# A change to a kernel

A Trainium2 kernel in raw Bass. Each change is traced through the code before it is run; then its result is given, and at the end why.

## The inputs

The reference program's inputs, by name, type and shape:

~~~text
L0_attn_x: float32 [4, 1024, 128]
L0_attn_Wqkv: float32 [128, 384]
L0_attn_Wo: float32 [128, 128]
L0_attn_conv_w: float32 [128, 7]
L0_ffn_gate_W: float32 [128, 8]
L0_ffn_W1: float32 [8, 128, 64]
L0_ffn_b1: float32 [8, 64]
L0_ffn_W2: float32 [8, 64, 128]
L0_ffn_b2: float32 [8, 128]
L0_ffn_Ws1: float32 [128, 64]
L0_ffn_bs1: float32 [64]
L0_ffn_Ws2: float32 [64, 128]
L0_ffn_bs2: float32 [128]
L0_ffn_route_scale: float32 []
~~~

## The kernel

This version passes the check below. Parts that the changes do not touch are left out, as marked.

~~~python
from contextlib import ExitStack
import numpy as np
import concourse.bass as bass
from concourse import mybir
F32 = mybir.dt.float32
BF16 = mybir.dt.bfloat16
ALU = mybir.AluOpType
ACT = mybir.ActivationFunctionType
AX_X = mybir.AxisListType.X
P = 128
HEADS = 8
HD = P // HEADS
# ... lines 13 to 15 left out
T = 1024
NT = T // P
HALF = 512
TPH = HALF // P
EPS = 1e-5
# ... lines 21 to 38 left out
FILL_FRONT = 5
FILL_X3, FILL_C4, FILL_LOGITS = 10, 4, 8
CH = 5
N_DMA = 16
# ... lines 43 to 47 left out
N_PRODUCTS = (4, 8, 11)
N_SOFTMAX_STEPS = 5
N_FIRST_STEPS = 4
N_SUMS, N_SIDE = 4, 2
N_FRONT = 3
# ... lines 53 to 58 stand in the diff
    return b * per_batch + n
def filled(b, use, half):
    return upto(b, N_PSA_FULL, PSA_AHEAD + 2 * use + half + 1)
def psF_bank(u, use):
    return upto(u, N_FRONT + N_HIDDEN, use) % 2
def freed(b, use, half):
    return upto(b, N_PSA_FREE, PSA_AHEAD + 2 * (use - (use > PSA_SCORES_T)) + half + 1)
class Chain:
    def __init__(self, sem, per_batch):
        self.sem, self.per_batch = sem, per_batch
    def start(self, eng, b):
        self.eng, self.b, self.n = eng, b, 0
    def __call__(self, ins):
        self.n += 1
        ins.then_inc(self.sem, 1)
        self.eng.wait_ge(self.sem, upto(self.b, self.per_batch, self.n))
    def done(self):
        assert self.n == self.per_batch, (self.n, self.per_batch)
def block_kernel(nc, x, Wqkv, Wo, conv_w, gate_W, W1, b1, W2, b2, Ws1, bs1, Ws2, bs2, route_scale, out):
    B = x.shape[0]
    x_tok = x.rearrange("b (j p) c -> b p j c", p=P)
    out_tok = out.rearrange("b (j p) c -> b p j c", p=P)
    with ExitStack() as ctx:
        def sb(name, shape, dt=F32):
            return ctx.enter_context(nc.sbuf_tensor(name, shape, dt))
        def psum(name, shape, dt=F32):
            return ctx.enter_context(nc.psum_tensor(name, shape, dt))
        def sem(name):
            return ctx.enter_context(nc.semaphore(name))
# ... lines 88 to 96 left out
        gate_sel = sb("gate_sel", [24, 4, P], BF16)
        table_load = sb("table_load", [P, 1])
        neg_half = sb("neg_half", [P, NT])
# ... lines 100 to 109 left out
        x_res = sb("x_res", [P, NT, P])
        xn = sb("xn", [P, NT, P])
        x2 = sb("x2", [P, NT, P])
        xn3 = sb("xn3", [P, NT, P])
# ... lines 114 to 116 left out
        mv = sb("mv", [P, NT, 2])
        neg_mean = sb("neg_mean", [P, 3, NT])
        var1, rstd1, nmr1 = sb("var1", [P, NT]), sb("rstd1", [P, NT]), sb("nmr1", [P, NT])
        ss2, var2, rstd2 = sb("ss2", [P, NT]), sb("var2", [P, NT]), sb("rstd2", [P, NT])
        ss3, var3, rstd3, nmr3 = sb("ss3", [P, NT]), sb("var3", [P, NT]), sb("rstd3", [P, NT]), sb("nmr3", [P, NT])
# ... lines 122 to 139 left out
        tapT = [sb(f"tapT{i}", [P, T]) for i in range(3)]
# ... lines 141 to 143 left out
        low_terms = space[:, n_terms:n_terms + T].rearrange("p (j c) -> p j c", c=P)
        hT = space[:, n_terms + T:n_terms + 2 * T]
        scoresT = space[:, 7 * T:8 * T]
        assert n_terms + 2 * T <= 8 * T
        x3T = sb("x3T", [P, T])
# ... lines 149 to 154 stand in the diff
        hid = sb("hid", [P, CH, T])
        y_out = sb("y_out", [P, NT, P])
        psA = psum("psA", [P, 2, HALF])
        psG = psum("psG", [P, 2, HALF])
        psH = psum("psH", [P, HALF])
        psY = psum("psY", [P, HALF])
        psF = psum("psF", [P, 2, HALF])
        wqkv_ld, conv_ld, wo_ld, ffn_ld = sem("wqkv_ld"), sem("conv_ld"), sem("wo_ld"), sem("ffn_ld")
        x_in_ld, x_res_ld, out_stored = sem("x_in_ld"), sem("x_res_ld"), [sem(f"out_stored{h}") for h in range(2)]
        pool_set, zeros_set, consts_ready = sem("pool_set"), sem("zeros_set"), sem("consts_ready")
        ident_ready = sem("ident_ready")
        w_zeroed, w_means, w_centred = sem("w_zeroed"), sem("w_means"), sem("w_centred")
        stats1 = sem("stats1")
        bn_done = sem("bn_done")
        first_step, first_var = sem("first_step"), sem("first_var")
        first_rstd, first_normed = sem("first_rstd"), sem("first_normed")
        ln1_ready, ln2_ready, ln3_ready, ln4_ready = sem("ln1_ready"), sem("ln2_ready"), sem("ln3_ready"), sem("ln4_ready")
        ln1_step, ln2_step, ln3_step, ln4_step = sem("ln1_step"), sem("ln2_step"), sem("ln3_step"), sem("ln4_step")
        xn_ready = sem("xn_ready")
        psA_full, psA_free, scores_read = sem("psA_full"), sem("psA_free"), sem("scores_read")
        k_feat, q_feat = sem("k_feat"), sem("q_feat")
        fk_ready, fq_ready = sem("fk_ready"), sem("fq_ready")
        kv_summed, kv_ready = sem("kv_summed"), sem("kv_ready")
        prod_ready, group_summed = sem("prod_ready"), sem("group_summed")
        logit_ready, prob_ready, softmax_step = sem("logit_ready"), sem("prob_ready"), sem("softmax_step")
        v_shifted, low_ready, low_used = sem("v_shifted"), sem("low_ready"), sem("low_used")
        terms_ready, terms_summed = sem("terms_ready"), sem("terms_summed")
        tap_scaled, sums_added, side_added = sem("tap_scaled"), sem("sums_added"), sem("side_added")
        first_ld, first_xn = [sem(f"first_ld{h}") for h in range(2)], [sem(f"first_xn{h}") for h in range(2)]
        first_turned, first_products, first_taps, first_added = sem("first_turned"), sem("first_products"), sem("first_taps"), sem("first_added")
        hT_ready, y_ready = sem("hT_ready"), sem("y_ready")
        ss2_ready, x2_ready, ss3_ready, xn3_ready = sem("ss2_ready"), sem("x2_ready"), sem("ss3_ready"), sem("xn3_ready")
        front_full, front_free = sem("front_full"), sem("front_free")
        hidden_full, hidden_free = sem("hidden_full"), sem("hidden_free")
# ... lines 189 to 196 stand in the diff
            return tile // TPH, bass.ts(tile % TPH, P)
        def first_bank(use, half):
            return {PSA_K: psA, PSA_Q: psF, PSA_V: psG, PSA_FK_TOK: psF}[use][:, half, :]
        def first_count(use, half):
            return 7 + half if use == PSA_V else 3 + 2 * half + (use == PSA_Q)
        def first_tap(tap):
            return (convT[0][:], tapT[0][:], tapT[1][:], tapT[2][:], gate_shared[:], x3T[:], hid[:, 0, :])[tap]
        def tap_home(b, tap):
            return (convT[b % 2], tapT[0], tapT[1], tapT[2], kexp, qexp, tapT[0])[tap][:]
        def product(eng, s, q, t0=0, t1=T):
            off = TERMS[SLOTS * q + s]
# ... lines 208 to 213 stand in the diff
            if u < 2 * B - 1:
                return psF[:, psF_bank(u, use), :]
            return psY[:] if use == C4 else psH[:]
        def last_chunk(u, c):
            return N_HIDDEN * (u - (2 * B - 2)) + c
        def hidden_bank(u, c):
            if u < 2 * B - 2:
                return psF[:, psF_bank(u, N_FRONT + c), :]
            return (psF[:, 0, :], psF[:, 1, :], psY[:], psA[:, 0, :])[LAST_BANKS[last_chunk(u, c)]]
        def attended(half):
            return psH[:] if half else psY[:]
        def outputs(u):
            if u < 2 * B - 3:
                return psG[:, 0, :] if u % 2 else psY[:]
            return psY[:] if u == 2 * B - 1 else psA[:, u % 2, :]
        def output_tile(u, n):
            return (psH if u == 2 * B - 1 and n >= TPH // 2 else outputs(u))[:, bass.ts(n, P)]
        def end_parts(u):
            return [range(0, TPH // 2), range(TPH // 2, TPH)] if u == 2 * B - 1 else [range(TPH)]
        def turned_gates(u):
            return (psG[0:24, 1, :] if u < 2 * B - 1 else psH[0:24, :]).bitcast(BF16)[:, 0:HALF]
        block = ctx.enter_context(nc.Block())
        @block.sync
        def _(sp):
            for half in range(2):
                tiles = slice(half * TPH, (half + 1) * TPH)
                sp.dma_start(x_in[:, tiles], x_tok[0][:, tiles]).then_inc(first_ld[half], 16)
# ... lines 241 to 243 left out
            sp.dma_start(x_res[:], x_tok[0]).then_inc(x_res_ld, 16)
# ... lines 245 to 264 left out
            def load_residual(b):
                sp.wait_ge(x2_ready, upto(b, NT, 0))
                sp.dma_start(x_res[:], x_tok[b]).then_inc(x_res_ld, 16)
# ... lines 268 to 275 left out
            def store(u):
                for part in end_parts(u):
                    sp.wait_ge(out_ready[u % 2], upto(u // 2, TPH, part[-1] + 1))
                    tiles = slice(u % 2 * TPH + part[0], u % 2 * TPH + part[-1] + 1)
                    sp.dma_start(out_tok[u // 2][:, tiles], y_out[:, tiles]).then_inc(out_stored[u % 2], 16)
# ... lines 281 to 292 left out
            for half in range(2):
                sp.wait_ge(out_stored[half], upto(B, N_DMA, half * N_DMA))
        N_FFN_LD = 16 * 12
        @block.gpsimd
        def _(pool):
# ... lines 298 to 323 left out
            def more_constants():
# ... lines 325 to 335 left out
                nc.gpsimd.memset(neg_half[0:1, 0:1], -0.5).then_inc(consts_ready, 1)
# ... lines 337 to 343 left out
            def first_conv(half):
                cols = bass.ts(half, HALF)
                for tap in range(1, TAPS):
# ... lines 347 to 349 left out
                    nc.gpsimd.tensor_tensor(convT[0][:, cols], convT[0][:, cols], first_tap(tap)[:, cols],
                                            ALU.add).then_inc(first_added, 1)
            def gate_constants():
# ... lines 353 to 358 left out
                nc.gpsimd.memset(neg_half[0:1, 0:1], -0.5).then_inc(consts_ready, 1)
            def rstd_of(var, src, scale, rstd, step, value, cols):
                nc.gpsimd.tensor_scalar(var[:, cols], src, scale, EPS, ALU.mult, ALU.add).then_inc(step, 1)
                pool.wait_ge(step, value)
                return nc.gpsimd.tensor_tensor(rstd[:, cols], var[:, cols], neg_half[:, cols], ALU.pow)
            def first_rstds():
                for half in range(2):
                    cols = slice(half * TPH, (half + 1) * TPH)
                    pool.wait_ge(first_var, half + 1)
                    nc.gpsimd.tensor_tensor(rstd1[:, cols], var1[:, cols], neg_half[:, cols],
                                            ALU.pow).then_inc(first_rstd, 1)
            def ln1(b):
# ... lines 371 to 374 left out
                rstd_of(var1, mv[:, :, 1], 1.0, rstd1, ln1_step, upto(b - 1, 2, 1), slice(0, NT)).then_inc(ln1_step, 1)
                pool.wait_ge(ln1_step, upto(b - 1, 2, 2))
                nc.gpsimd.tensor_tensor(nmr1[:], neg_mean[:, b % 3, :], rstd1[:], ALU.mult).then_inc(ln1_ready, 1)
            def add_tap(b, into, tap, added):
                nc.gpsimd.dma_start(tap_home(b, into), tap_home(b, tap), accum_op=ALU.add).then_inc(added, N_DMA)
# ... lines 380 to 383 left out
            def sum_taps_second(b):
                pool.wait_ge(tap_scaled, upto(b - 1, TAPS, 6))
                pool.wait_ge(sums_added, N_DMA * upto(b - 1, N_SUMS, 1))
                add_tap(b, 0, 4, sums_added)
                pool.wait_ge(side_added, N_DMA * upto(b - 1, N_SIDE, 1))
                add_tap(b, 2, 5, side_added)
            def sum_taps_third(b):
                pool.wait_ge(tap_scaled, upto(b - 1, TAPS, 7))
                pool.wait_ge(sums_added, N_DMA * upto(b - 1, N_SUMS, 2))
                add_tap(b, 0, 6, sums_added)
                pool.wait_ge(sums_added, N_DMA * upto(b - 1, N_SUMS, 3))
                pool.wait_ge(side_added, N_DMA * upto(b - 1, N_SIDE, 2))
                add_tap(b, 0, 2, sums_added)
            def ln2(u):
                pool.wait_ge(ss2_ready, u + 1)
                cols = slice(u % 2 * TPH, (u % 2 + 1) * TPH)
                rstd_of(var2, ss2[:, cols], 1.0 / P, rstd2, ln2_step, u + 1, cols).then_inc(ln2_ready, 1)
            def ln3(u):
                pool.wait_ge(ss3_ready, u + 1)
                cols = slice(u % 2 * TPH, (u % 2 + 1) * TPH)
                rstd_of(var3, ss3[:, cols], 1.0 / P, rstd3, ln3_step, upto(u, 2, 1), cols).then_inc(ln3_step, 1)
# ... lines 405 to 410 stand in the diff
                for i, part in enumerate(end_parts(u)):
                    pool.wait_ge(ss4_ready, u + 1 + i)
                    cols = slice(u % 2 * TPH + part[0], u % 2 * TPH + part[-1] + 1)
                    rstd_of(var4, ss4[:, cols], 1.0 / P, rstd4, ln4_step, u + 1 + i, cols).then_inc(ln4_ready, 1)
            def add_residual(u):
                tiles = slice(0, TPH)
                pool.wait_ge(out_scaled, u // 2 + 1)
                nc.gpsimd.tensor_tensor(y_out[:, tiles, :], y_out[:, tiles, :], x2[:, tiles, :],
                                        ALU.add).then_inc(out_ready[0], TPH)
# ... lines 420 to 424 left out
            for b in range(B + 1):
                attn, ffn, more = b < B, b >= 1, b < B - 1
                u0, u1 = 2 * b - 2, 2 * b - 1
                if ffn:
# ... lines 429 to 431 left out
                if attn and b:
                    sum_taps_second(b)
                if more:
                    ln1(b + 1)
                if ffn and attn:
                    ln3(u1)
                if attn and b:
                    sum_taps_third(b)
                if ffn and attn:
# ... lines 441 to 444 left out
                    first_conv(1)
                if attn:
                    ln2(2 * b)
                if more:
                    sum_taps_first(b + 1)
# ... lines 450 to 456 stand in the diff
        @block.scalar
        def _(act):
            def copy(dst, src):
                return nc.scalar.activation(dst, src, ACT.Copy)
            def evacuate(b, use, half, dst):
                act.wait_ge(psA_full, filled(b, use, half))
                copy(dst, psA[:, half, :]).then_inc(psA_free, 1)
            def normalise1(b, tiles=range(NT)):
                act.wait_ge(ln1_ready, upto(b - 1, 1, 1))
                act.wait_ge(psA_free, freed(b - 2, PSA_X, 1))
                for j in tiles:
                    nc.scalar.activation(xn[:, j, :], x_in[:, j, :], ACT.Identity, bias=nmr1[:, j:j + 1],
                                         scale=rstd1[:, j:j + 1]).then_inc(xn_ready, 1)
            def first_normalise():
                act.wait_ge(first_normed, 1)
                for j in range(TPH):
                    last = nc.scalar.activation(xn[:, j, :], x_in[:, j, :], ACT.Identity, bias=nmr1[:, j:j + 1],
                                                scale=rstd1[:, j:j + 1])
                last.then_inc(first_xn[0], 1)
# ... lines 476 to 478 left out
            def first_evacuations():
                for half in range(2):
                    first_evacuate(PSA_K, half, kT[:, PRE + half * HALF:PRE + (half + 1) * HALF])
                    first_evacuate(PSA_Q, half, qT[:, bass.ts(half, HALF)])
                for half in range(2):
                    first_evacuate(PSA_V, half, vT[:, VPRE + half * HALF:VPRE + (half + 1) * HALF])
# ... lines 485 to 492 left out
            def evacuate_x(b):
                if b >= 2:
                    act.wait_ge(y_ready, upto(b - 1, 2, 0))
# ... lines 496 to 506 left out
            def scale_taps(b, taps):
                for tap in taps:
# ... lines 509 to 518 left out
                    elif tap == 6:
                        act.wait_ge(sums_added, N_DMA * upto(b - 1, N_SUMS, 1))
                    nc.scalar.activation(tap_home(b, tap), vT[:, VPRE - tap:VPRE - tap + T], ACT.Copy,
                                         scale=cw[:, TAPS - 1 - tap:TAPS - tap]).then_inc(tap_scaled, 1)
            def key_parts(b):
                act.wait_ge(psA_free, freed(b - 1, PSA_Q, 1))
                if b >= 2:
                    act.wait_ge(sums_added, N_DMA * upto(b - 1, N_SUMS, 0))
# ... lines 527 to 551 left out
            def norm2(u):
                act.wait_ge(y_ready, u + 1)
                for n, j in enumerate(unit_tiles(u)):
                    last = nc.scalar.activation(squares[:, j, :], attended(u % 2)[:, bass.ts(n, P)], ACT.Square,
                                                accum_out=ss2[:, j:j + 1])
                last.then_inc(ss2_ready, 1)
            def norm3_squares(u):
                for n, j in enumerate(unit_tiles(u)):
                    act.wait_ge(x2_ready, upto(u, TPH, n + 1))
                    last = nc.scalar.activation(squares[:, j, :], x2_of(u)[:, j, :], ACT.Square,
                                                bias=neg_mean[:, u // 2 % 3, j:j + 1], accum_out=ss3[:, j:j + 1])
                last.then_inc(ss3_ready, 1)
            def normalise3(u):
                act.wait_ge(ln3_ready, u + 1)
                for j in unit_tiles(u):
                    last = nc.scalar.activation(xn3[:, j, :], x2_of(u)[:, j, :], ACT.Identity, bias=nmr3[:, j:j + 1],
                                                scale=rstd3[:, j:j + 1])
                last.then_inc(xn3_ready, 1)
# ... lines 570 to 580 left out
            def hidden(u, chunks):
                if u == 0:
                    act.wait_ge(ffn_ld, N_FFN_LD)
                for c in chunks:
                    act.wait_ge(hidden_full, upto(u, N_HIDDEN, c + 1))
                    nc.scalar.activation(hid[:, c, half_cols(u)], hidden_bank(u, c), ACT.Gelu,
                                         bias=b1c[:, c:c + 1]).then_inc(hidden_free, 1)
# ... lines 588 to 590 left out
            def gates_expert_major(u):
                act.wait_ge(gates_turned, u + 1)
                copy(gT[:, u % 2, :], turned_gates(u)).then_inc(gT_ready, 1)
            def gate_rows(u):
                act.wait_ge(gT_ready, u + 1)
                copy(hid[0:24, 4, half_cols(u)], gT[:, u % 2, :]).then_inc(shared_ready, 1)
            def norm4(u):
# ... lines 598 to 600 left out
                for i, part in enumerate(end_parts(u)):
                    act.wait_ge(experts_summed, u + 1 + i)
                    for n in part:
                        j = unit_tiles(u)[n]
                        last = nc.scalar.activation(kept[:, n, :], output_tile(u, n), ACT.Square,
                                                    accum_out=ss4[:, j:j + 1])
                    last.then_inc(ss4_ready, 1)
            def scale_outputs(u):
                if u >= 2:
                    act.wait_ge(out_stored[0], upto(u // 2, N_DMA, 0))
                act.wait_ge(ln4_ready, u + 1)
                for j in range(TPH):
                    last = nc.scalar.activation(y_out[:, j, :], outputs(u)[:, bass.ts(j, P)], ACT.Copy,
                                                scale=rstd4[:, j:j + 1])
                last.then_inc(out_scaled, 1)
# ... lines 616 to 622 left out
            for b in range(B + 1):
                attn, ffn, more = b < B, b >= 1, b < B - 1
                u0, u1 = 2 * b - 2, 2 * b - 1
                if attn:
# ... lines 627 to 642 left out
                    if ffn:
                        normalise3(u1)
                        hidden(u0, range(2, 4))
# ... lines 646 to 650 left out
                    if ffn:
# ... lines 652 to 654 left out
                    if more:
                        evacuate_x(b + 1)
                        evacuate_k(b + 1)
                    if ffn:
                        hidden(u1, range(0, 2))
                    if ffn:
                        norm4(u0)
                    if more:
                        evacuate_q(b + 1)
                    if ffn:
                        scale_outputs(u0)
                    if ffn:
                        hidden(u1, range(2, 4))
                        shared_hidden(u1)
                        gates_expert_major(u1)
                        gate_rows(u1)
                    if more:
                        key_parts(b + 1)
                        query_parts(b + 1)
                    norm2(2 * b)
# ... lines 675 to 682 stand in the diff
                    if more:
                        token_major_v(b + 1)
                        token_major_fk(b + 1)
                        norm3_squares(2 * b)
                        norm2(2 * b + 1)
                        scale_taps(b + 1, range(4, 5))
                        normalise3(2 * b)
                        if ffn:
# ... lines 691 to 704 stand in the diff
                    shared_hidden(u1)
                    gate_rows(u1)
                    norm4(u0 - 1)
                    norm4(u0)
                    norm4(u1)
        @block.vector
        def _(dve):
            nc.vector.memset(w1[:, 4 * P:5 * P], 0.0).then_inc(w_zeroed, 1)
            nc.vector.memset(w2[:, 4, :], 0.0).then_inc(w_zeroed, 1)
            nc.vector.memset(hid[0:32, 4, :], 1.0)
            nc.vector.memset(hid[32:HID, 4, :], 0.0)
            nc.vector.memset(ksum_sel[:], 0.0).then_inc(zeros_set, 1)
            def first_norm():
                first_chain.start(dve, 0)
                for half in range(2):
                    dve.wait_ge(first_ld[half], N_DMA)
                    tiles = range(half * TPH, (half + 1) * TPH)
                    cols = slice(half * TPH, (half + 1) * TPH)
                    for j in tiles:
                        last = nc.vector.bn_stats(bn[:, j, :], x_in[:, j, :])
                    first_chain(last)
                    for j in tiles:
                        last = nc.vector.bn_aggr(mv[:, j, :], bn[:, j, :])
                    first_chain(last)
                    nc.vector.tensor_scalar(var1[:, cols], mv[:, cols, 1], EPS, None, ALU.add).then_inc(first_var, 1)
                for half in range(2):
                    cols = slice(half * TPH, (half + 1) * TPH)
                    dve.wait_ge(first_rstd, half + 1)
                    nc.vector.scalar_tensor_tensor(out=nmr1[:, cols], in0=mv[:, cols, 0], scalar=-1.0,
                                                   in1=rstd1[:, cols], op0=ALU.mult,
                                                   op1=ALU.mult).then_inc(first_normed, 1)
                dve.wait_ge(first_normed, 2)
                for j in range(TPH, NT):
                    last = nc.vector.tensor_scalar(xn[:, j, :], x_in[:, j, :], rstd1[:, j:j + 1], nmr1[:, j:j + 1],
                                                   ALU.mult, ALU.add)
                last.then_inc(first_xn[1], 1)
                nc.vector.tensor_scalar(neg_mean[:, 0, :], mv[:, :, 0], -1.0, None, ALU.mult)
                for half in range(2):
                    dve.wait_ge(psA_full, filled(-1, PSA_X, half))
                    nc.vector.tensor_copy(xnT[0][:, bass.ts(half, HALF)], psA[:, half, :]).then_inc(first_turned, 1)
            def stats(b):
                dve.wait_ge(x_in_ld, upto(b, N_DMA, 0))
                for j in range(NT):
                    last = nc.vector.bn_stats(bn[:, j, :], x_in[:, j, :])
                last.then_inc(bn_done, 1)
                dve.wait_ge(bn_done, upto(b - 1, 1, 1))
                for j in range(NT):
                    last = nc.vector.bn_aggr(mv[:, j, :], bn[:, j, :])
                last.then_inc(stats1, 1)
            def centre_weights():
# ... lines 755 to 759 left out
                nc.vector.tensor_reduce(row_mean[:, 1:1 + CH], w2[:], AX_X, ALU.add).then_inc(w_means, 1)
                dve.wait_ge(w_means, 1)
                nc.vector.tensor_scalar(row_mean[:], row_mean[:], 1.0 / P, None, ALU.mult).then_inc(w_means, 1)
# ... lines 763 to 766 left out
            def key_features(b):
                dve.wait_ge(k_feat, upto(b, 1, 1))
                nc.vector.scalar_tensor_tensor(out=fkT[:], in0=kexp[:], scalar=1.0, in1=fkT[:], op0=ALU.min,
                                               op1=ALU.add, accum_out=ksum[:]).then_inc(fk_ready, 1)
            def query_features(b):
                dve.wait_ge(q_feat, upto(b, 1, 1))
                nc.vector.scalar_tensor_tensor(out=fqT[:], in0=qexp[:], scalar=1.0, in1=fqT[:], op0=ALU.min,
                                               op1=ALU.add).then_inc(fq_ready, 1)
            def products(b, s, beside=lambda n: None):
                if s == 0 and b:
                    dve.wait_ge(psA_free, freed(b - 1, PSA_Q, 1))
                if s == 1:
                    dve.wait_ge(y_ready, upto(b, 2, 0))
# ... lines 780 to 791 left out
            def linear_state(b, beside):
# ... lines 793 to 796 left out
                nc.vector.tensor_tensor(kv[:], psY[:, 0:P], head_mask[:], ALU.mult).then_inc(kv_ready, 1)
# ... lines 798 to 823 left out
            def weigh_low(b):
                dve.wait_ge(low_ready, upto(b, 1, 1))
                for half, src in enumerate((psH, psY)):
                    tiles = slice(half * TPH, (half + 1) * TPH)
# ... lines 828 to 832 left out
            def weigh(b, j, beside):
# ... lines 834 to 838 left out
                def term(m0, m1, src):
                    w = prob[:, j, m0:m1, :].unsqueeze(3).to_broadcast([P, m1 - m0, HEADS, HD])
                    dst = terms[:, j % TERM_BUFS, m0:m1, :].rearrange("p m (h d) -> p m h d", d=HD)
                    return nc.vector.tensor_tensor(dst, src.rearrange("p m (h d) -> p m h d", d=HD), w, ALU.mult)
# ... lines 843 to 852 left out
            def add_conv(b, half):
                dve.wait_ge(terms_summed, upto(b, NT, TPH * (half + 1)))
                if b:
                    dve.wait_ge(sums_added, N_DMA * upto(b - 1, N_SUMS, N_SUMS))
                else:
                    dve.wait_ge(first_added, (TAPS - 1) * (half + 1))
                cols = bass.ts(half, HALF)
                nc.vector.tensor_tensor(hT[:, cols], psH[:], convT[b % 2][:, cols], ALU.add).then_inc(hT_ready, 1)
            def residual(u, beside=lambda n: None):
                b, half = u // 2, u % 2
                dve.wait_ge(x_res_ld, upto(b, N_DMA, 16))
                dve.wait_ge(ln2_ready, u + 1)
                if 0 < b < B - 1:
                    dve.wait_ge(out_ready[half], upto(b, TPH, 0))
                for j in range(half * TPH, (half + 1) * TPH):
                    nc.vector.scalar_tensor_tensor(out=x2_of(u)[:, j, :], in0=attended(half)[:, bass.ts(j % TPH, P)],
# ... lines 869 to 874 stand in the diff
                m1, c1, m2, c2, msum, mrec = (t[:] for t in gmax)
                tt, ts, red = nc.vector.tensor_tensor, nc.vector.tensor_scalar, nc.vector.tensor_reduce
                rec, copy = nc.vector.reciprocal, nc.vector.tensor_copy
                def spread(t):
                    return t.unsqueeze(2).to_broadcast(bc)
                for n in steps:
# ... lines 881 to 884 left out
                    if n == 0:
                        ins = ts(den_, gexp[:], 1.0, None, ALU.add)
                    elif n == 1:
                        ins = rec(sig, den_)
                    elif n == 2:
                        ins = ts(score, sig, rscale[:], None, ALU.mult)
                    elif n == 3:
                        ins = red(m1, score, AX_X, ALU.max)
                    elif n == 4:
                        ins = tt(eq, score, spread(m1), ALU.is_equal)
                    elif n == 5:
                        ins = tt(cand, eq, first_pref[:], ALU.mult)
                    elif n == 6:
                        ins = red(c1, cand, AX_X, ALU.max)
                    elif n == 7:
                        ins = tt(one1, cand, spread(c1), ALU.is_equal)
                    elif n == 8:
                        ins = nc.vector.scalar_tensor_tensor(out=rest, in0=one1, scalar=-BIG, in1=score,
                                                             op0=ALU.mult, op1=ALU.add)
                    elif n == 9:
# ... lines 905 to 911 left out
                    elif n == 13:
                        ins = tt(one2, cand, spread(c2), ALU.is_equal)
                    elif n == 14:
                        ins = tt(both, one1, one2, ALU.add)
                    elif n == 15:
                        ins = tt(both, both, score, ALU.mult)
                    elif n == 16:
                        ins = tt(msum, m1, m2, ALU.add)
                    elif n == 17:
                        ins = rec(mrec, msum)
                    elif n == 18:
                        ins = tt(g, both, spread(mrec), ALU.mult)
                    elif n == 19:
# ... lines 925 to 927 left out
                    elif n == 20:
                        ins = tt(rest, g, gparts[:, :, 0, :], ALU.subtract)
                    elif n == 21:
                        ins = copy(gparts[:, :, 1, :], rest)
                    elif n == 22:
                        ins = tt(cand, rest, gparts[:, :, 1, :], ALU.subtract)
                    else:
                        ins = copy(gparts[:, :, 2, :], cand)
                    ins.then_inc(gate_step, 1)
            def gate_hidden(u, chunks):
                cols = bass.ts(u % 2, HALF)
                for c in chunks:
# ... lines 940 to 946 stand in the diff
                    dve.wait_ge(out_stored[u % 2], upto(u // 2, N_DMA, 0))
                for i, part in enumerate(end_parts(u)):
                    dve.wait_ge(ln4_ready, u + 1 + i)
                    for n in part:
                        j = u % 2 * TPH + n
                        nc.vector.scalar_tensor_tensor(out=y_out[:, j, :], in0=output_tile(u, n), scalar=rstd4[:, j:j + 1],
                                                       in1=x2_of(u)[:, j, :], op0=ALU.mult,
                                                       op1=ALU.add).then_inc(out_ready[u % 2], 1)
# ... lines 955 to 957 left out
            for b in range(B + 1):
                attn, ffn, more = b < B, b >= 1, b < B - 1
                u0, u1 = 2 * b - 2, 2 * b - 1
                if attn:
# ... lines 962 to 966 left out
                    if more and b:
# ... lines 968 to 970 left out
                def gate_step_of(u, first):
                    def beside(n):
                        if attn and ffn:
                            gates(u, (first + n,))
                    return beside
                if attn and not more:
# ... lines 977 to 984 stand in the diff
                    linear_state(b, gate_step_of(u0, 3 if more else 0))
                    if b == 0:
                        stats(b + 1)
                        centre_weights()
                        dve.wait_ge(consts_ready, 2)
                    if ffn:
                        gates(u0, range(5 if more else 2, 24))
                    softmax_logits(b)
                    if ffn:
                        gate_hidden(u0, range(0, 4))
                    softmax_weights(b)
                    weigh_low(b)
                    for j in range(NT):
# ... lines 998 to 1010 stand in the diff
                else:
                    gates(u0, range(0, 24))
                    done = 0
                    for c, step in enumerate(LAST_GATE_STEPS):
# ... lines 1015 to 1023 left out
        def _(pe):
            def claim_psA(b, use, half):
# ... lines 1026 to 1028 left out
                elif use == PSA_SCORES and b == 0:
                    pe.wait_ge(psA_free, freed(b, PSA_V_TOK, half))
                elif use == PSA_V_TOK:
# ... lines 1032 to 1034 left out
            def turn(b, use, src):
                for j in range(NT):
                    h, cols = bank(j)
# ... lines 1038 to 1079 left out
            def linear_state(b, first):
                if not first:
                    pe.wait_ge(x2_ready, upto(b, NT, -TPH))
# ... lines 1083 to 1086 left out
            def sum_heads(b, s):
# ... lines 1088 to 1093 left out
                for half in range(2):
                    if s == 0:
                        claim_psA(b, PSA_SCORES, half)
                    cols = bass.ts(half, HALF)
# ... lines 1098 to 1112 left out
            def low(b):
                pe.wait_ge(kv_ready, b + 1)
                if b:
                    pe.wait_ge(x2_ready, upto(b, NT, 0))
# ... lines 1117 to 1120 left out
            def sum_terms(b, j):
# ... lines 1122 to 1124 left out
                elif j == TPH:
                    pe.wait_ge(hT_ready, upto(b, 2, 1))
                dst = psH[:, bass.ts(j % TPH, P)]
# ... lines 1128 to 1133 left out
            def output(b, half):
# ... lines 1135 to 1137 left out
                for j in range(TPH * half, TPH * (half + 1)):
                    dst = attended(half)[:, bass.ts(j % TPH, P)]
                    pe.matmul(dst, hT[:, bass.ts(j, P)], wo[:], start=True, stop=False)
                    ins = pe.matmul(dst, xnT[b % 2][:, bass.ts(j, P)], ident[:], is_transpose=True, start=False, stop=True)
                ins.then_inc(y_ready, 1)
            def unit_tiles(u):
                return range(u % 2 * TPH, (u % 2 + 1) * TPH)
            def half_cols(u):
                return bass.ts(u % 2, HALF)
            def turn_x3(u):
                if u == 2 * B - 1:
                    pe.wait_ge(front_free, upto(u, N_FRONT, 0))
                elif u:
# ... lines 1151 to 1157 stand in the diff
            def gate_logits(u):
                if 0 < u < 2 * B - 1:
                    pe.wait_ge(hidden_free, upto(u, N_HIDDEN, 0))
                if u < 2 * B - 2 and u % 2:
                    keep_busy(FILL_C4, front(u, C4))
                pe.wait_ge(front_free, upto(u, N_FRONT, 1))
                pe.matmul(front(u, C4), w1[:, 4 * P:5 * P], x3T[:, half_cols(u)], start=True, stop=True).then_inc(front_full, 1)
            def turn_logits(u):
                if u < 2 * B - 2 and u % 2:
                    keep_busy(FILL_LOGITS, front(u, LOGITS))
                pe.wait_ge(front_free, upto(u, N_FRONT, 2))
                for n, j in enumerate(unit_tiles(u)):
                    ins = pe.transpose(front(u, LOGITS)[:, bass.ts(n, EXPERTS)], gate_shared[0:EXPERTS, bass.ts(j, P)],
                                       ident[0:EXPERTS, 0:EXPERTS])
                ins.then_inc(front_full, 1)
            def hidden(u, chunks):
                for c in chunks:
                    k = last_chunk(u, c)
                    if k in (2, 3):
                        pe.wait_ge(front_free, upto(u + 1, N_FRONT, 2))
                    elif k > 3:
                        before = max(i for i in range(k) if LAST_BANKS[i] == LAST_BANKS[k])
                        pe.wait_ge(hidden_free, upto(2 * B - 2, N_HIDDEN, before + 1))
                    elif k >= 0:
                        pe.wait_ge(front_free, upto(u, N_FRONT, N_FRONT - k))
                    elif c >= 2:
                        pe.wait_ge(hidden_free, upto(u, N_HIDDEN, c - 1))
                    else:
                        pe.wait_ge(front_free, upto(u, N_FRONT, c + 2))
                    pe.matmul(hidden_bank(u, c), w1[:, bass.ts(c, P)], x3T[:, half_cols(u)],
                              start=True, stop=True).then_inc(hidden_full, 1)
            def gates_expert_major(u):
# ... lines 1190 to 1193 left out
                for n in range(TPH):
                    ins = pe.transpose(dst[:, bass.ts(n, P)], gparts[:, n].rearrange("p a e -> p (a e)"), identb[:])
                ins.then_inc(gates_turned, 1)
            def spread_gates(u, chunks):
                for c in chunks:
                    if c == 0 and u == 0:
                        pe.wait_ge(consts_ready, 3)
                    if c == 0 and u % 2 == 0 and 0 < u < 2 * B - 2:
# ... lines 1202 to 1210 stand in the diff
                elif u % 2 == 0:
                    pe.wait_ge(low_used, u // 2 + 2)
                pe.wait_ge(hidden_free, upto(u, N_HIDDEN, 4))
                pe.wait_ge(shared_ready, upto(u, 2, 2))
                for n in tiles:
                    j = u % 2 * TPH + n
                    for c in (CH - 1, *range(CH - 1)):
                        if n == tiles[0] and c < CH - 1:
                            pe.wait_ge(gated, upto(u, 4, c + 1))
                        ins = pe.matmul(output_tile(u, n), hid[:, c, bass.ts(j, P)], w2[:, c, :],
                                        start=(c == CH - 1), stop=(c == CH - 2))
                    if n in [part[-1] for part in end_parts(u)]:
                        ins.then_inc(experts_summed, 1)
            def keep_busy(n, bank=psH):
                for k in range(n):
                    pe.transpose(bank[:, bass.ts(k % TPH, P)], ident[:], ident[:])
            pe.wait_ge(ident_ready, 1)
            keep_busy(WARM_UP, psG[:, 0, :])
# ... lines 1229 to 1231 left out
            for b in range(B + 1):
                attn, ffn, more = b < B, b >= 1, b < B - 1
                u0, u1 = 2 * b - 2, 2 * b - 1
                if attn:
# ... lines 1236 to 1267 left out
                    if ffn:
                        spread_gates(u0, range(0, 2))
                        gate_logits(u1)
                        spread_gates(u0, range(2, 4))
                        turn_logits(u1)
                    if more:
                        project_k(b + 1)
                    if ffn:
                        hidden(u1, range(0, 2))
                    if b == 0:
                        project_q(b + 1)
                    if ffn:
                        experts_out(u0)
                    if b == 0:
                        keep_busy(FIRST_FILL_TERMS, psG[:, 1, :])
                    for j in range(NT):
                        if ffn:
                            if j == 2:
                                hidden(u1, range(2, 4))
                            if j == 4:
                                gates_expert_major(u1)
                            if j in (5, 6):
                                spread_gates(u1, range(2 * (j - 5), 2 * (j - 4)))
                        if more:
# ... lines 1292 to 1294 left out
                                project_v(b + 1)
                        sum_terms(b, j)
                        if j == TPH:
                            output(b, 0)
                    output(b, 1)
# ... lines 1300 to 1319 stand in the diff
                    spread_gates(u0, range(0, 2))
                    hidden(u1, (0,))
                    spread_gates(u0, (2,))
# ... lines 1323 to 1336 stand in the diff
def kernel(**inputs):
    import concourse.bacc as bacc
    from concourse.bass_utils import run_bass_kernel_spmd
    nc = bacc.Bacc("TRN2", target_bir_lowering=False, num_devices=1)
    arrays, args = {}, []
# ... lines 1342 to 1352 left out
~~~

## The check

Each version is built for the chip and then run in the instruction-level simulator with its race detector on. The run must end, and the outputs must be finite and agree with the reference within bounds. A version can fail by a data race, a semaphore race, a deadlock, NaN or inf, wrong values, a read of memory that it has not written, or a refusal by the build. The simulator fills memory that was never written with NaN and refuses most reads of bytes that still belong to an earlier tile.

## Change 1, to the kernel above

~~~diff
--- before.py
+++ after.py
@@ -53,6 +53,7 @@
 N_HIDDEN = 4
 X3, C4, LOGITS = range(N_FRONT)
 N_GATE_STEPS = 24
+N_LAST_STEPS = 4
 LAST_BANKS = (0, 1, 2, 3, 0, 1, 2, 0)
 LAST_GATE_STEPS = (12, 15, 18, 21)
 def upto(b, per_batch, n):
@@ -149,6 +150,7 @@
         gate_shared = sb("gate_shared", [P, T])
         gexp = sb("gexp", [P, TPH, EXPERTS])
         gtmp = [sb(f"gtmp{i}", [P, TPH, EXPERTS]) for i in range(10)]
+        cross = sb("cross", [P, TPH])
         gmax = [sb(f"gmax{i}", [P, TPH]) for i in range(6)]
         gparts = sb("gparts", [P, TPH, 3, EXPERTS], BF16)
         gT = sb("gT", [24, 2, HALF], BF16)
@@ -189,8 +191,10 @@
         gates_turned, shared_ready = sem("gates_turned"), sem("shared_ready")
         gate_spread, gated = sem("gate_spread"), sem("gated")
         gate_step, gT_ready, experts_summed = sem("gate_step"), sem("gT_ready"), sem("experts_summed")
+        last_step, last_var, last_rstd, last_xn3 = sem("last_step"), sem("last_var"), sem("last_rstd"), sem("last_xn3")
         ss4_ready, out_scaled = sem("ss4_ready"), sem("out_scaled")
         out_ready = [sem(f"out_ready{h}") for h in range(2)]
+        last_chain = Chain(last_step, N_LAST_STEPS)
         softmax_chain = Chain(softmax_step, N_SOFTMAX_STEPS)
         first_chain = Chain(first_step, N_FIRST_STEPS)
         def bank(tile):
@@ -208,6 +212,8 @@
             t0 = max(t0, HALF if off == 512 else 0)
             return eng.tensor_tensor(prods[:, QUADS * (s % 2) + q, t0:t1], qT[:, t0:t1],
                                      kT[:, PRE - off + t0:PRE - off + t1], ALU.mult)
+        def spread_bank(u, c):
+            return psF[:, 3 - c, :] if u == 2 * B - 1 and c >= 2 else psG[:, c % 2, :]
         def x2_of(u):
             return x2[:] if u < 2 * B - 2 else qexp[:].rearrange("p (j c) -> p j c", c=P)
         def front(u, use):
@@ -405,6 +411,10 @@
                 pool.wait_ge(ln3_step, upto(u, 2, 2))
                 nc.gpsimd.tensor_tensor(nmr3[:, cols], neg_mean[:, u // 2 % 3, cols], rstd3[:, cols],
                                         ALU.mult).then_inc(ln3_ready, 1)
+            def last_ln3():
+                pool.wait_ge(last_var, 1)
+                nc.gpsimd.tensor_tensor(rstd3[:, TPH:NT], var3[:, TPH:NT], neg_half[:, TPH:NT],
+                                        ALU.pow).then_inc(last_rstd, 1)
             def ln4(u):
                 if u == 2 * B - 1:
                     pool.wait_ge(out_ready[1], upto(B - 1, TPH, 0))
@@ -450,7 +460,7 @@
                 if attn:
                     ln3(2 * b)
                 if not attn:
-                    ln3(u1)
+                    last_ln3()
                     ln4(u0 - 1)
                     ln4(u0)
                     ln4(u1)
@@ -675,8 +685,8 @@
                     if not more:
                         norm3_squares(2 * b)
                         nc.scalar.activation(table_load[:], neg_half[:, 0:1], ACT.Exp)
+                        normalise3(2 * b)
                         norm2(2 * b + 1)
-                        normalise3(2 * b)
                     if more:
                         evacuate_v(b + 1)
                         scale_taps(b + 1, range(0, 4))
@@ -691,14 +701,13 @@
                             norm4(u1)
                 else:
                     evacuate_x3(u0)
-                    norm3_squares(u1)
                     gate_logits(u0)
-                    normalise3(u1)
                     evacuate_x3(u1)
                     gate_logits(u1)
                     shared_hidden(u0)
+                    hidden(u0, range(0, 2))
                     gates_expert_major(u0)
-                    hidden(u0, range(0, 4))
+                    hidden(u0, range(2, 4))
                     gate_rows(u0)
                     hidden(u1, range(0, 4))
                     gates_expert_major(u1)
@@ -869,6 +878,32 @@
                                                    scalar=rstd2[:, j:j + 1],
                                                    in1=x_res[:, j, :], op0=ALU.mult, op1=ALU.add).then_inc(x2_ready, 1)
                     beside(j % TPH)
+            def last_variance():
+                u, tiles = 2 * B - 1, slice(TPH, NT)
+                scratch = tapT[0][:, 0:HALF].rearrange("p (j c) -> p j c", c=P)
+                dve.wait_ge(ss2_ready, u + 1)
+                dve.wait_ge(x_res_ld, upto(u // 2, N_DMA, N_DMA))
+                last_chain.start(dve, 0)
+                for n, j in enumerate(range(TPH, NT)):
+                    ins = nc.vector.scalar_tensor_tensor(out=scratch[:, n, :], in0=attended(1)[:, bass.ts(n, P)], scalar=2.0 / P,
+                                                         in1=x_res[:, j, :], op0=ALU.mult, op1=ALU.mult,
+                                                         accum_out=cross[:, n:n + 1])
+                last_chain(ins)
+                dve.wait_ge(ln2_ready, u + 1)
+                last_chain(nc.vector.scalar_tensor_tensor(out=var3[:, tiles], in0=ss2[:, tiles], scalar=1.0 / P,
+                                                          in1=rstd2[:, tiles], op0=ALU.mult, op1=ALU.mult))
+                last_chain(nc.vector.tensor_tensor(var3[:, tiles], var3[:, tiles], cross[:], ALU.add))
+                last_chain(nc.vector.tensor_tensor(var3[:, tiles], var3[:, tiles], rstd2[:, tiles], ALU.mult))
+                nc.vector.scalar_tensor_tensor(out=var3[:, tiles], in0=var3[:, tiles], scalar=EPS,
+                                               in1=mv[:, tiles, 1], op0=ALU.add, op1=ALU.add).then_inc(last_var, 1)
+            def last_normalise():
+                u = 2 * B - 1
+                dve.wait_ge(last_rstd, 1)
+                dve.wait_ge(x2_ready, upto(u, TPH, TPH))
+                for j in range(TPH, NT):
+                    last = nc.vector.tensor_scalar(xn3[:, j, :], x2_of(u)[:, j, :], neg_mean[:, u // 2 % 3, j:j + 1],
+                                                   rstd3[:, j:j + 1], ALU.add, ALU.mult)
+                last.then_inc(last_xn3, 1)
             def gates(u, steps):
                 bc = [P, TPH, EXPERTS]
                 den_, sig, score, eq, cand, one1, rest, one2, both, g = (t[:] for t in gtmp)
@@ -940,7 +975,7 @@
                     dve.wait_ge(gate_spread, upto(u, 4, c + 1))
                     if u >= 2 * B - 2:
                         dve.wait_ge(hidden_free, upto(u, N_HIDDEN, c + 1))
-                    nc.vector.tensor_tensor(hid[:, c, cols], hid[:, c, cols], psG[:, c % 2, :],
+                    nc.vector.tensor_tensor(hid[:, c, cols], hid[:, c, cols], spread_bank(u, c),
                                             ALU.mult).then_inc(gated, 1)
             def finish(u):
                 if u >= 2:
@@ -977,8 +1012,12 @@
                     products(b, 2)
                 if attn and b >= 2:
                     finish(u0 - 1)
+                if not attn:
+                    last_variance()
                 if ffn:
                     residual(u1)
+                if not attn:
+                    last_normalise()
                 if more:
                     products(b, 2, gate_step_of(u0, 0))
                 if attn:
@@ -998,13 +1037,16 @@
                         def two_gate_steps(n):
                             if ffn and j < TPH:
                                 gates(u1, range(2 * (3 * j + n), 2 * (3 * j + n + 1)))
+                        if j == NT - 1 and not more:
+                            residual(2 * b)
                         weigh(b, j, two_gate_steps)
                         if ffn:
                             if j in (5, 7):
                                 gate_hidden(u1, range(j - 5, j - 3))
                         if j == TPH:
                             add_conv(b, 0)
-                    residual(2 * b)
+                    if more:
+                        residual(2 * b)
                     add_conv(b, 1)
                     if more:
                         key_features(b + 1)
@@ -1151,7 +1193,10 @@
                     pe.wait_ge(hidden_free, upto(u, N_HIDDEN, -1))
                 if 0 < u < 2 * B - 2 and u % 2 == 0:
                     keep_busy(FILL_X3, front(u, X3))
-                pe.wait_ge(xn3_ready, u + 1)
+                if u == 2 * B - 1:
+                    pe.wait_ge(last_xn3, 1)
+                else:
+                    pe.wait_ge(xn3_ready, u + 1)
                 for n, j in enumerate(unit_tiles(u)):
                     ins = pe.transpose(front(u, X3)[:, bass.ts(n, P)], xn3[:, j, :], ident[:])
                 ins.then_inc(front_full, 1)
@@ -1202,9 +1247,11 @@
                         pe.wait_ge(out_ready[1], upto(u // 2, TPH, 0))
                     if c < 2:
                         pe.wait_ge(gT_ready, u + 1)
-                    if c >= 2 or u == 2 * B - 1:
+                    if u == 2 * B - 1 and c >= 2:
+                        pe.wait_ge(hidden_free, upto(u, N_HIDDEN, 2 * c - 2))
+                    elif c >= 2 or u == 2 * B - 1:
                         pe.wait_ge(gated, upto(u, 4, c - 1))
-                    pe.matmul(psG[:, c % 2, :], gate_sel[:, c, :], gT[:, u % 2, :], start=True, stop=True).then_inc(gate_spread, 1)
+                    pe.matmul(spread_bank(u, c), gate_sel[:, c, :], gT[:, u % 2, :], start=True, stop=True).then_inc(gate_spread, 1)
             def experts_out(u, tiles=range(TPH)):
                 if u >= 2 * B - 3:
                     pe.wait_ge(scores_read, 2 * B)
@@ -1300,20 +1347,21 @@
                     if more:
                         token_major_v(b + 1)
                         token_major_fk(b + 1)
-                    if ffn:
-                        experts_out(u1, range(TPH if more else TPH - 1))
+                    if ffn and more:
+                        experts_out(u1)
                 else:
                     spare = psA[:, 0, :]
                     turn_x3(u0)
-                    experts_out(u0 - 1, range(TPH - 1, TPH))
+                    experts_out(u0 - 1, range(0, 1))
                     gate_logits(u0)
-                    keep_busy(FILL_FRONT, spare)
+                    experts_out(u0 - 1, range(1, 2))
                     turn_logits(u0)
+                    experts_out(u0 - 1, range(2, 3))
                     hidden(u0, range(0, 2))
                     turn_x3(u1)
                     keep_busy(FILL_FRONT, spare)
                     gate_logits(u1)
-                    keep_busy(FILL_FRONT, spare)
+                    experts_out(u0 - 1, range(3, TPH))
                     turn_logits(u1)
                     hidden(u0, range(2, 4))
                     gates_expert_major(u0)
@@ -1323,14 +1371,11 @@
                     hidden(u1, (1,))
                     spread_gates(u0, (3,))
                     hidden(u1, range(2, 4))
+                    experts_out(u0, (0,))
                     gates_expert_major(u1)
-                    experts_out(u0, (0,))
-                    spread_gates(u1, range(0, 2))
                     experts_out(u0, (1,))
-                    spread_gates(u1, (2,))
-                    experts_out(u0, (2,))
-                    spread_gates(u1, (3,))
-                    experts_out(u0, (3,))
+                    spread_gates(u1, range(0, 4))
+                    experts_out(u0, range(2, TPH))
                     experts_out(u1)
 _INS = ['L0_attn_x', 'L0_attn_Wqkv', 'L0_attn_Wo', 'L0_attn_conv_w', 'L0_ffn_gate_W', 'L0_ffn_W1', 'L0_ffn_b1',
         'L0_ffn_W2', 'L0_ffn_b2', 'L0_ffn_Ws1', 'L0_ffn_bs1', 'L0_ffn_Ws2', 'L0_ffn_bs2', 'L0_ffn_route_scale']
~~~

### Trace

1. Hunks in order.
   - Constants: N_LAST_STEPS = 4.
   - SBUF: `cross` [P,4] fp32, 16 bytes.
   - Semaphores: last_step, last_var, last_rstd, last_xn3, and `last_chain`.
   - `spread_bank`: for u=2B-1, chunk 2 moves to psF bank 1 and chunk 3 to psF bank 0.
   - Pool: `last_ln3` replaces ln3(2B-1) and writes rstd3 columns 4..7.
   - Scalar: normalise3(2B-2) goes before norm2(2B-1). norm3_squares and normalise3 of 2B-1 are gone. hidden(u0) is split around gates_expert_major(u0).
   - Vector: `last_variance` and `last_normalise` are new (tapT[0] scratch, var3, xn3). gate_hidden reads spread_bank. residual(2B-2) moves before weigh(b,7).
   - PE: turn_x3 waits on last_xn3, spread_gates waits on hidden_free, and the pieces of experts_out(2B-3) and experts_out(2B-2) are rearranged.

2. `last_chain`. `last_chain(ins)` is called after the four cross products, then three times for var3, which makes 4 increments and waits for 1, 2, 3, 4 (upto(0,4,n)=n). The fifth instruction increments last_var to 1. Only the Vector engine increments or waits on last_step, and each wait needs all prior increments. The earlier three cross instructions carry no increment. The fourth does, and ScalarE/VectorE queues are strict FIFO, so its completion covers them. This closes.

3. Algebra of last_variance. x2 = rstd2·a + x, where a is the attended output. Its variance is rstd2²·ss2/P + rstd2·(2/P)·Σa·x + var(x), given that a has zero mean. The code forms (ss2/P·rstd2 + cross)·rstd2 + EPS + mv[...,1], the same expression. The zero mean of a was already assumed, because norm3_squares used neg_mean of x for x2. Does mv still hold batch B-1? stats(b+1) runs under `more`, so the last call is stats(B-1). The x_res wait is upto(B-1,16,16), as in residual. accum_out with op1=mult must sum. key_features uses it with op1=add only, and the Trainium skill does not say whether op1 affects the reduction for this instruction. Some doubt stays here.

4. Scratch tapT[0][:, 0:512]. Are DMAs still reading it? tapT[0] is home to taps 1 and 6. `add_tap(b, 0, 6, sums_added)` is the third sum, and add_conv on the Vector engine waited for sums_added = 16·upto(b-1,4,4) at j=4 of b=B-1. All sums are complete by then, and the fourth sum waited for side_added, so the side sums are too. Later taps do not exist. Closed.

5. psH access in last_variance. norm2(2B-1) on Scalar reads psH. The Vector engine waits `ss2_ready, u + 1` = 2B first, so the two reads are ordered. The next PE write to psH is turn_x3(2B-1), which waits last_xn3 ≥ 1, after the Vector engine's residual and normalise. Closed.

6. Columns 4..7 of var3, rstd3 and xn3. Pool's ln3(2B-3) read var3 before its later ln2(2B-1), and the Vector engine waits ln2_ready 2B before writing var3. Scalar's read of rstd3 in normalise3(2B-3) precedes norm2(2B-1), hence ss2_ready, last_var and the Pool write. PE's read of xn3 for 2B-3 precedes y_ready 2B. last_normalise waits last_rstd and x2_ready 8B. It computes (x2 + neg_mean)·rstd3 with slot (B-1)%3, which equals the old form. All closed.

7. residual(2B-2) at j=7, before weigh(b,7). Can it deadlock? It needs ln2_ready 2B-1, from ss2, from y_ready 2B-1, from PE output(b,0). That is issued at PE j=4 after add_conv(b,0), which the Vector engine does at its j=4. On Scalar, hidden(u1,2..3), gates_expert_major(u1) and gate_rows(u1) come before norm2(2b). The PE side of these is at j=2 and j=4, and the Vector engine's gate steps end at j=3. No edge leads back to weigh 7. The write goes into qexp, home of tap 5, whose DMA is covered by step 4. The psY read has norm2 ordered before it through ss2_ready. Closed.

8. Scalar order: normalise3(2B-2) before norm2(2B-1). It waits ln3_ready 2B-1, and Pool's `ln3(2 * b)` in iteration B-1 depends on norm3_squares(2B-2), already issued. Where Pool issues ln2(2B-1) is left out. The printed iteration B-1 has only ln2(2b), so the left-out lines at the start of iteration B are its only remaining place, after ln3. No cycle in the printed lines.

9. spread_bank for u=2B-1. Hidden chunks k=4..7 take LAST_BANKS 0,1,2,0: psF0, psF1, psY, psF0. Spread c=2 writes psF1 after hidden_free upto(u,4,2), so chunk 1 has been read. Spread c=3 writes psF0 after upto(u,4,4), so chunk 3 has been read. c=0 and c=1 wait gated upto(u,4,-1) and upto(u,4,0), which free psG0 and psG1 of u0. gate_hidden waits gate_spread c+1 and reads the same banks through `spread_bank(u, c)`. No later psF writer exists. Closed.

10. Could these new waits hang? Scalar's hidden(u1) needs PE hidden(u1,2..3), issued earlier. k=7 waits for the fifth hidden_free of the pair, k=6 for the third. Scalar runs hidden(u0,0..1), gates_expert_major(u0), then hidden(u0,2..3). PE issues u0 chunks 2 and 3 before gates_expert_major(u0), waiting front_free count 2 of u1, which Scalar's gate_logits(u1) gives before shared_hidden(u0). No cycle.

11. experts_out(2B-3) spread through iteration B. It outputs to psA1; keep_busy uses psA0, and the first experts_out piece waits scores_read 2B before any keep_busy. Increments occur only at n=3, in range(3,TPH), so experts_summed still gets one. hid half 1 is rewritten by Scalar only after hidden_full of u1, a later PE matmul. The gated wait to 4 still comes ahead of gates_expert_major(u0), which writes psG1. turn_x3(u0) now comes first and uses psF0, for which it waits hidden_free upto(u,4,-1), chunk 2 of 2B-3, the last psF0 user. Closed.

12. experts_out(2B-2) in pieces (0), (1), 2..3. psA0 held hidden chunk 3, and hidden_free upto(u,4,4) guards it. Each piece's columns form complete groups, so a `start=True` in the same bank clears bits of finished sums only. For 2B-1, psH's turned gates are read before gT_ready, which the spreads waited on.

13. Operands: Pool's pow is SBUF only. Each Vector instruction has at most one PSUM input, and pairs of SBUF inputs start at partition 0. Removed ss3_ready, ln3_ready and xn3_ready increments for 2B-1 have no printed waiter left.

14. Weighing: the riskiest new access is spread chunk 3 into psF0, closed by `hidden_free, upto(u, N_HIDDEN, 2 * c - 2)`. The residual doubts are accum_out with op1=mult and left-out waits. The forecast is that the version passes.

Verdict before the run: it passes the check (chance of passing: 83 in 100).

### Result

The version passed the check. It also gave the right result on a Trainium2 chip.

## Why change 1 passed

A near version failed with a data race:

~~~text
PsumBankConflict: PSUM bank conflict (core 0): DVE READ(psH) and the earlier Activation READ(psH) both use PSUM bank 4, partitions 0-31, and nothing orders them: the earlier instruction is Activation instruction #311 and engine DVE is only synchronized with Activation instructions through #298.
Prior Instruction I-1023 : ACT Activation out=[dt.float32@squares_set+896:[[1024, 128], [1, 128]], dt.float32@ss2_set+7:[[8, 128], [1, 1]]] in=[dt.float32@psH_set+384:[[512, 128], [1, 128]], 0, 1, 0] func=ActivationFunctionType.Square  update:S[ss2_ready]++1
[cut]
~~~

From that version to this one:

~~~diff
--- before.py
+++ after.py
@@ -882,5 +882,5 @@
                 u, tiles = 2 * B - 1, slice(TPH, NT)
                 scratch = tapT[0][:, 0:HALF].rearrange("p (j c) -> p j c", c=P)
-                dve.wait_ge(y_ready, u + 1)
+                dve.wait_ge(ss2_ready, u + 1)
                 dve.wait_ge(x_res_ld, upto(u // 2, N_DMA, N_DMA))
                 last_chain.start(dve, 0)
~~~

The easiest place to break was `last_variance`. Its four cross products read `attended(1)`, which is psH, while Scalar's `norm2(2 * b + 1)` squares the same bank.

What keeps them apart is `dve.wait_ge(ss2_ready, u + 1)`. `norm2` increments `ss2_ready` once, on its last Square, after its own `y_ready` wait. The value 2B therefore means that PE has written the bank and Scalar has finished reading it.

The near version waited on `y_ready` there. That orders Vector behind PE only. Its later `ln2_ready` wait, which does follow the squares, stands after the cross products.

The message fits. The Prior Instruction is the Square reading `psH_set+384` into `ss2_set+7`, tile 7 and the last of the four, carrying `S[ss2_ready]++1`. Vector was synchronized with Activation only through #298, not #311. The printed part does not identify the Vector instruction; it is likely a cross product.

The deciding rule is in the message and in the Trainium skill's PSUM page: two engines may not use one bank and quadrant unordered, two reads included. The page reports `PSUM_COLLISION` and wrong data for colliding reads. The near version on a chip: not run.

The moved chunks are kept safe too, by `hidden_free, upto(u, N_HIDDEN, 2 * c - 2)`: value 2 frees psF bank 1, value 4 frees bank 0.

The trace in hindsight. Step 5 decided it: it named both readers of psH and closed them with the `ss2_ready` wait at 2B, the very line the near version lacked. 

Recounted: four `last_chain` increments; chunks k=4..7 in banks 0, 1, 2, 0; k=6 and k=7 wait for the third and fifth `hidden_free`; gate steps end at j=3.

Step 8 placed `ln2(2B-1)` in left-out Pool lines, and step 3 relied on unseen lines for the last `stats` call. Step 10 took a `front_free` increment from the unprinted body of `gate_logits`. The pass settles step 3's doubt about `accum_out` with `op1=ALU.mult` as far as the check's bounds show, and the chip's right result agrees.

To carry over. When a change adds a second engine's read of a PSUM bank, check that its wait covers the other engine's last read there, not merely the matmul or transpose that filled the bank.
